# A change to a kernel

A Trainium2 kernel in raw Bass. Each change is traced through the code before it is run; then its result is given, and at the end why.

## The inputs

From the reference program:

~~~python
kernel_name = 'mk_adj_resnorm_d1_adj_r2_98479e'
_drawn_inputs = setup_inputs
def setup_inputs(seed: int=0):
    np.random.seed(seed)
    _w = jnp.asarray
    def _rec_inputs():
        import jax
        import jax.numpy as jnp
        _gk = jax.random.key(seed)
        x = 7.22e-05 + 1 * jax.random.normal(jax.random.fold_in(_gk, 1), (128, 64, 256), jnp.float32)
        _a = jax.random.bernoulli(jax.random.fold_in(_gk, 2), 0.125, (64, 64))
        adj = _a.astype(jnp.int32)
        return (x, adj)
    x, adj = _rec_inputs()
    def _L0_gnn_setup():
        import jax, jax.numpy as jnp
        import numpy as np
        LEAKY_ALPHA = 0.01
        NEG_INF = -1000000000.0
        LN_EPS = 1e-05
        def _gat_heads(x, adj, W, a):
            O = W.shape[-1]
            Wh = jnp.einsum('bnf,hfo->bhno', x, W)
            f1 = jnp.einsum('bhno,ho->bhn', Wh, a[:, :O])
            f2 = jnp.einsum('bhno,ho->bhn', Wh, a[:, O:])
            e = f1[:, :, :, None] + f2[:, :, None, :]
            e = jnp.where(e > 0, e, LEAKY_ALPHA * e)
            e = jnp.where(adj[None, None] > 0, e, NEG_INF)
            attn = jax.nn.softmax(e, axis=-1)
            return jnp.einsum('bhnm,bhmo->bhno', attn, Wh)
        key = jax.random.key(seed)
        ks = jax.random.split(key, 10)
        B, N, F_in, F_hid, H, F_out, D_ff = (8, 1024, 256, 256, 4, 256, 256)
        s = 0.05
        return {'enc_inputs': jax.random.normal(ks[0], (B, N, F_in), jnp.float32), 'adj': jax.random.randint(ks[1], (N, N), 0, 2, jnp.int32), 'W_heads': jax.random.normal(ks[2], (H, F_in, F_hid), jnp.float32) * s, 'a_heads': jax.random.normal(ks[3], (H, 2 * F_hid), jnp.float32) * s, 'W_out': jax.random.normal(ks[4], (H * F_hid, F_out), jnp.float32) * s, 'a_out': jax.random.normal(ks[5], (2 * F_out,), jnp.float32) * s, 'w1': jax.random.normal(ks[6], (F_out, D_ff), jnp.float32) * s, 'b1': jnp.zeros((D_ff,), jnp.float32), 'w2': jax.random.normal(ks[7], (D_ff, F_out), jnp.float32) * s, 'b2': jnp.zeros((F_out,), jnp.float32), 'ln_gamma': jnp.ones((F_out,), jnp.float32), 'ln_beta': jnp.zeros((F_out,), jnp.float32)}
    _L0_gnn_all = _L0_gnn_setup()
    _L0_gnn_in = {k: v for k, v in _L0_gnn_all.items() if k in ('W_heads', 'a_heads', 'W_out', 'a_out', 'w1', 'b1', 'w2', 'b2', 'ln_gamma', 'ln_beta')}
    del _L0_gnn_all
    return {'x': x, 'adj': adj, 'L0_gnn_W_heads': _L0_gnn_in['W_heads'], 'L0_gnn_a_heads': _L0_gnn_in['a_heads'], 'L0_gnn_W_out': _L0_gnn_in['W_out'], 'L0_gnn_a_out': _L0_gnn_in['a_out'], 'L0_gnn_w1': _L0_gnn_in['w1'], 'L0_gnn_b1': _L0_gnn_in['b1'], 'L0_gnn_w2': _L0_gnn_in['w2'], 'L0_gnn_b2': _L0_gnn_in['b2'], 'L0_gnn_ln_gamma': _L0_gnn_in['ln_gamma'], 'L0_gnn_ln_beta': _L0_gnn_in['ln_beta']}
def setup_inputs(seed=0):
    import zlib
    import numpy as np
    out = dict(_drawn_inputs(seed))
    spreads = {'L0_gnn_b1': (0.0, 0.1),
     'L0_gnn_b2': (0.0, 0.1),
     'L0_gnn_ln_gamma': (1.0, 0.2),
     'L0_gnn_ln_beta': (0.0, 0.1)}
    factors = {}
    for name, (base, spread) in spreads.items():
        noise = np.random.default_rng([zlib.crc32(name.encode()), seed]).standard_normal(out[name].shape)
        drawn = base * np.exp(spread * noise) if base else spread * noise
        out[name] = jnp.asarray(drawn.astype(out[name].dtype))
    for name, factor in factors.items():
        out[name] = (out[name] * factor).astype(out[name].dtype)
    return out
~~~

## The kernel

This version passes the check below. Parts that the changes do not touch are left out, as marked.

~~~python
from contextlib import ExitStack
import numpy as np
import concourse.bass as bass
from concourse import mybir
F32 = mybir.dt.float32
F32R = mybir.dt.float32r
BF16 = mybir.dt.bfloat16
I32 = mybir.dt.int32
ALU = mybir.AluOpType
ACT = mybir.ActivationFunctionType
X = mybir.AxisListType.X
P = 128
T = 4
BIG = float(2.0 ** 100)
ALPHA = 0.01
EPS = 1e-5
def build(nc, x, adj, W_heads, a_heads, W_out, a_out, w1, b1, w2, b2, ln_gamma, ln_beta, out):
    B, N, F = x.shape
    HD, _, O = W_heads.shape
    FT, OT = F // P, O // P
    KT = HD * OT
    GROUPS = B * N // (P * T)
    ROWS = P * T
    WC = O + 2
# ... lines 25 to 30 stand in the diff
        def sb(name, shape, dt=F32):
            return ctx.enter_context(nc.sbuf_tensor(name, [P] + shape, dt))[:]
        def sem(name):
            return ctx.enter_context(nc.semaphore(name))
        ident = sb("ident", [P])
# ... lines 36 to 42 stand in the diff
        mask_b = sb("mask_b", [2, HD, N], BF16)
        half = sb("half", [T])
        W_hi, W_lo = sb("W_hi", [FT, HD, O], F32R), sb("W_lo", [FT, HD, O], F32R)
        Wo_hi, Wo_lo = sb("Wo_hi", [KT, WC], F32R), sb("Wo_lo", [KT, WC], F32R)
        w1_hi, w1_lo = sb("w1_hi", [OT, O], F32R), sb("w1_lo", [OT, O], F32R)
        w2_hi, w2_lo = sb("w2_hi", [OT, O], F32R), sb("w2_lo", [OT, O], F32R)
        score_w = sb("score_w", [FT, 2, HD])
# ... lines 50 to 63 stand in the diff
        h_full = [h_work[:, i * OT * ROWS:(i + 1) * OT * ROWS].rearrange("p (o n) -> p o n", o=OT) for i in range(2)]
# ... lines 65 to 77 stand in the diff
        spare = sb("spare", [1])
        st1, mv1 = sb("st1", [T, 6]), sb("mv1", [T, 2])
# ... lines 80 to 111 stand in the diff
        h_min = sem("h_min")
        hh_done, hl_done = sem("hh_done"), sem("hl_done")
        w_done, w_hi_s, w_lo_s = sem("w_done"), sem("w_hi_s"), sem("w_lo_s")
        g12_out, diag2_ready = sem("g12_out"), sem("diag2_ready")
        s2_done, sm2, exp2 = sem("s2_done"), sem("sm2"), sem("exp2")
        pt2_done, pt2_hi, pt2_lo = sem("pt2_done"), sem("pt2_hi"), sem("pt2_lo")
        o_done, o_expd, o_min, o_elu = sem("o_done"), sem("o_expd"), sem("o_min"), sem("o_elu")
        oh_done, ol_done = sem("oh_done"), sem("ol_done")
        h1_done, h1_relu = sem("h1_done"), sem("h1_relu")
        h1h_done, h1l_done = sem("h1h_done"), sem("h1l_done")
        ff_done = sem("ff_done")
        ln1, ln1_pow, ln1_norm = sem("ln1"), sem("ln1_pow"), sem("ln1_norm")
        xr_loaded, resid = sem("xr_loaded"), sem("resid")
        ln2, ln2_pow, ln2_norm = sem("ln2"), sem("ln2_pow"), sem("ln2_norm")
# ... lines 126 to 178 stand in the diff
                load_xr(p - 1)
            periods(sp, period)
            sp.wait_ge(stored, 16 * GROUPS)
        @block.gpsimd
        def _(pool):
            g_ = nc.gpsimd
            g_.memset(ident, 0.0).then_inc(s_const, 1)
            pool.wait_ge(s_const, 1)
# ... lines 187 to 217 stand in the diff
                if h == 0 and later(g):
                    pool.wait_ge(w_done, 2 * g)
                pool.wait_ge(h_elu, 4 * g + h + 1)
                pool.wait_ge(hh_done, 4 * g + h + 1)
                g_.tensor_sub(h_lo[:, h], h_full[h % 2], h_hi[:, h].bitcast(F32)).then_inc(hl_done, 1)
            def o_low(g):
# ... lines 224 to 229 left out
                g_.tensor_sub(o_lo, o_full, o_hi.bitcast(F32)).then_inc(ol_done, 1)
            def inverse_root(g, ln, mv_eps, rs, done):
# ... lines 232 to 234 left out
                g_.tensor_tensor(rs, mv_eps, half, ALU.pow).then_inc(done, 1)
            def residual(g):
                if not has(g):
                    return
                pool.wait_ge(xr_loaded, 16 * (g + 1))
                g_.tensor_add(xr, xr, beta_sb.unsqueeze(1).broadcast_to([P, T, O])).then_inc(resid, 1)
# ... lines 241 to 288 stand in the diff
                act.wait_ge(sm2, 9 * g + 6)
                s_.activation(e2, e2, ACT.Exp).then_inc(exp2, 1)
            def pt_high(g, u):
                if not has(g):
                    return
                act.wait_ge(pt_done, 2 * g + u + 1)
                if u == 0 and later(g):
                    act.wait_ge(y_done, 4 * g)
                copy(att1T_hi[:, 2 * u:2 * u + 2].rearrange("p t h n -> p t (h n)"), light[u]).then_inc(pt_hi, 1)
            def y_high(g, t):
                if not has(g):
                    return
                act.wait_ge(y_done, 4 * g + t + 1)
                if t == 0 and later(g):
                    act.wait_ge(h_done, 4 * g)
                copy(Y_hi[:, :, :, t].rearrange("p f h n -> p (f h) n"),
                     heavy[t % 2].rearrange("p f (h n) -> p (f h) n", n=P)).then_inc(y_hi, 1)
            def h_exps(g, h):
# ... lines 307 to 311 left out
                s_.activation(h_full[h % 2], heavy[h % 2], ACT.Exp).then_inc(h_expd, 1)
            def h_high(g, h):
# ... lines 314 to 318 left out
                copy(h_hi[:, h], h_full[h % 2]).then_inc(hh_done, 1)
# ... lines 320 to 333 left out
            def o_exps(g):
# ... lines 335 to 337 left out
                if later(g):
                    act.wait_ge(ol_done, g)
                s_.activation(o_full, light[1], ACT.Exp).then_inc(o_expd, 1)
            def o_high(g):
# ... lines 342 to 346 left out
                copy(o_hi, o_full).then_inc(oh_done, 1)
            def h1_act(g):
# ... lines 349 to 354 left out
                s_.activation(h1_full[:, 1], light[1][:, 1], ACT.Relu, bias=b1_sb[:, 1:2]).then_inc(h1_relu, 1)
# ... lines 356 to 358 left out
                copy(h1_hi, h1_full).then_inc(h1h_done, 1)
            def norm(dst, src, rs, nm, done):
                for t in range(T):
                    last = s_.activation(dst[:, t], src[:, t], ACT.Identity, bias=nm[:, t:t + 1], scale=rs[:, t:t + 1])
                last.then_inc(done, 1)
            def norm_1(g):
# ... lines 365 to 367 left out
                if later(g):
                    act.wait_ge(resid, 3 * g)
                norm(yn, tiles(light[1], O), rs1, nm1, ln1_norm)
            def norm_2(g):
# ... lines 372 to 378 stand in the diff
                h_high(p, 0)
                h_exps(p, 1)
                exp_2(p - 1)
# ... lines 382 to 390 left out
                h_high(p, 3)
                y_high(p + 1, 1)
                o_exps(p - 1)
# ... lines 394 to 403 stand in the diff
        @block.vector
        def _(dve):
            v_ = nc.vector
            setup = [0]
            def link(ins):
                setup[0] += 1
                ins.then_inc(s_setup, 1)
# ... lines 411 to 459 stand in the diff
                    dve.wait_ge(read, g)
                J = e.shape[1]
                own_b = own.unsqueeze(2).broadcast_to([P, J, N])
                v_.reduce_max(mx, psum, axis=X).then_inc(sm, 1)
# ... lines 464 to 467 left out
                v_.scalar_tensor_tensor(e, e, ALPHA, e, ALU.mult, ALU.max).then_inc(sm, 1)
                dve.wait_ge(sm, 9 * g + 3)
                v_.scalar_tensor_tensor(ml, mx, ALPHA, mx, ALU.mult, ALU.max).then_inc(sm, 1)
                dve.wait_ge(sm, 9 * g + 5)
                v_.tensor_sub(e, e, ml.unsqueeze(2).broadcast_to([P, J, N])).then_inc(sm, 1)
            def softmax(g, exp, sm, e, z, att, transposed, n):
                dve.wait_ge(exp, g + 1)
                J = e.shape[1]
                v_.reduce_sum(z, e, axis=X).then_inc(sm, 1)
                dve.wait_ge(sm, 9 * g + 7)
                v_.reciprocal(z, z).then_inc(sm, 1)
# ... lines 479 to 487 stand in the diff
            def row(ap):
                return ap.rearrange("p t h -> p (t h)")
            def scores_1(g):
                if has(g):
                    scores(g, s_done, sm1, tiles(light[0], HD * N).rearrange("p t (h m) -> p (t h) m", m=N),
# ... lines 493 to 499 stand in the diff
                           g12[:, :, 0:1].rearrange("p t c -> p (t c)"), e2, mx2, ml2, exp2)
            def softmax_2(g):
                if has(g):
                    softmax(g, exp2, sm2, e2, z2, att2, pt2_done, 1)
            def pt_low(g, u):
# ... lines 505 to 507 left out
                if u == 0 and later(g):
                    dve.wait_ge(y_done, 4 * g)
                hi, lo = ((a[:, 2 * u:2 * u + 2].rearrange("p t h n -> p t (h n)")) for a in (att1T_hi, att1T_lo))
                v_.tensor_sub(lo, light[u], hi.bitcast(F32)).then_inc(pt_lo, 1)
            def y_low(g, t):
# ... lines 513 to 517 left out
                hi, lo = (a[:, :, :, t].rearrange("p f h n -> p (f h) n") for a in (Y_hi, Y_lo))
                v_.tensor_sub(lo, heavy[t % 2].rearrange("p f (h n) -> p (f h) n", n=P), hi.bitcast(F32)
                              ).then_inc(y_lo, 1)
            def h_finish(g, h):
# ... lines 522 to 525 left out
                v_.tensor_scalar(full, full, 1.0, -1.0, ALU.min, ALU.add).then_inc(h_min, 1)
                dve.wait_ge(h_min, 4 * g + h + 1)
                v_.tensor_max(full, heavy[h % 2], full).then_inc(h_elu, 1)
            def w_low(g, u):
                if not has(g):
                    return
                dve.wait_ge(w_hi_s, 2 * g + u + 1)
                if u == 0 and later(g):
# ... lines 534 to 542 stand in the diff
                dve.wait_ge(pt2_hi, g + 1)
                if later(g):
                    dve.wait_ge(o_done, g)
                v_.tensor_sub(att2T_lo.rearrange("p t n -> p (t n)"), light[1][:, 0],
                              att2T_hi.rearrange("p t n -> p (t n)").bitcast(F32)).then_inc(pt2_lo, 1)
            def o_finish(g):
# ... lines 549 to 551 left out
                v_.tensor_scalar(o_full, o_full, 1.0, -1.0, ALU.min, ALU.add).then_inc(o_min, 1)
                dve.wait_ge(o_min, g + 1)
                v_.tensor_max(o_full, light[1], o_full).then_inc(o_elu, 1)
            def h1_low(g):
# ... lines 556 to 560 left out
                v_.tensor_sub(h1_lo, h1_full, h1_hi.bitcast(F32)).then_inc(h1l_done, 1)
            def stats(g, ln, src, st, mv, ve):
                for t in range(T):
                    last = v_.bn_stats(st[:, t], src[:, t])
                last.then_inc(ln, 1)
                dve.wait_ge(ln, 4 * g + 1)
                v_.memset(spare, 0.0)
                for t in range(T):
                    last = v_.bn_aggr(mv[:, t], st[:, t])
                last.then_inc(ln, 1)
                dve.wait_ge(ln, 4 * g + 2)
                v_.tensor_scalar(ve.unsqueeze(2), mv[:, :, 1:2], EPS, None, ALU.add).then_inc(ln, 1)
# ... lines 573 to 576 left out
            def stats_1(g):
                if has(g):
# ... lines 579 to 581 left out
                    stats(g, ln1, tiles(light[1], O), st1, mv1, ve1)
# ... lines 583 to 585 left out
            def stats_2(g):
                if has(g):
# ... lines 588 to 594 stand in the diff
            def period(p):
                shift_1(p - 2)
# ... lines 597 to 611 left out
                scores_1(p + 2)
                w_low(p, 0)
                softmax_1(p + 2)
                h1_low(p - 1)
                stats_2(p - 2)
# ... lines 617 to 623 stand in the diff
            def three(out_, pairs, first=True, last=True):
                n = len(pairs)
                for i, ((ahi, alo), (bhi, blo)) in enumerate(pairs):
                    mm(out_, ahi, bhi, start=first and i == 0, stop=False)
                    mm(out_, ahi, blo, start=False, stop=False)
                    ins = mm(out_, alo, bhi, start=False, stop=last and i == n - 1)
                return ins
            pe.wait_ge(s_front, 1)
# ... lines 632 to 648 stand in the diff
                                 score_w[:, ft].rearrange("p w h -> p (w h)"), start=ft == 0, stop=ft == FT - 1)
                ins.then_inc(f_done, 1)
# ... lines 651 to 679 stand in the diff
                        pe.wait_ge(h_elu, 4 * (g - 1) + 3 + t)
# ... lines 681 to 689 stand in the diff
                    return
                if h == 0:
# ... lines 692 to 698 stand in the diff
                    o = slice(ot * P, (ot + 1) * P)
                    ins = three(heavy[h % 2][:, ot],
                                [((W_hi[:, ft, h, o], W_lo[:, ft, h, o]),
                                  (Y_hi[:, ft, h].rearrange("p t n -> p (t n)"), Y_lo[:, ft, h].rearrange("p t n -> p (t n)")))
                                 for ft in range(FT)])
                ins.then_inc(h_done, 1)
            def project(g, u):
# ... lines 706 to 713 left out
                for t in range(2 * u, 2 * u + 2):
                    n = slice(t * P, (t + 1) * P)
                    ins = three(heavy[u][:, t - 2 * u, 0:WC],
                                [((h_hi[:, k // OT, k % OT, n], h_lo[:, k // OT, k % OT, n]), (Wo_hi[:, k], Wo_lo[:, k]))
                                 for k in range(KT)])
                ins.then_inc(w_done, 1)
# ... lines 720 to 731 stand in the diff
                    return
                pe.wait_ge(sm2, 9 * g + 9)
                if has(g + 2):
                    pe.wait_ge(pt_lo, 2 * (g + 2) + 2)
                elif later(g):
                    pe.wait_ge(ln1_norm, g)
                for t in range(T):
                    ins = nc.tensor.transpose(light[1][:, 0, t * P:(t + 1) * P], att2[:, t], ident)
                ins.then_inc(pt2_done, 1)
            def attend_2(g):
# ... lines 742 to 745 left out
                for t in range(T):
                    n = slice(t * P, (t + 1) * P)
                    for ot in range(OT):
                        o = slice(ot * P, (ot + 1) * P)
                        ins = three(light[1][:, ot, n], [((wh_hi[:, t, o], wh_lo[:, t, o]), (att2T_hi[:, t], att2T_lo[:, t]))])
                ins.then_inc(o_done, 1)
            def ffn_in(g):
                if not has(g):
                    return
                pe.wait_ge(ol_done, g + 1)
                for ft in range(OT):
                    f = slice(ft * P, (ft + 1) * P)
                    ins = three(light[1][:, ft], [((w1_hi[:, ot, f], w1_lo[:, ot, f]), (o_hi[:, ot], o_lo[:, ot]))
                                                  for ot in range(OT)])
                ins.then_inc(h1_done, 1)
            def ffn_out(g):
# ... lines 762 to 764 left out
                ps = tiles(light[1], O)
                for t in range(T):
                    n = slice(t * P, (t + 1) * P)
                    mm(ps[:, t], ones_b, b2_rows, start=True, stop=False)
                    three(ps[:, t], [((h1_hi[:, ft, n], h1_lo[:, ft, n]), (w2_hi[:, ft], w2_lo[:, ft])) for ft in range(OT)],
                          first=False, last=False)
                    for ot in range(OT):
                        o = slice(ot * P, (ot + 1) * P)
                        mm(ps[:, t, o], o_hi[:, ot, n], ident_r, start=False, stop=False)
                        ins = mm(ps[:, t, o], o_lo[:, ot, n], ident_r, start=False, stop=ot == OT - 1)
# ... lines 775 to 781 stand in the diff
                head(p, 2)
                att_transpose(p + 1, 0)
# ... lines 784 to 801 left out
def kernel(**inputs):
# ... lines 803 to 812 left out
    shape = inputs["x"].shape
# ... lines 814 to 816 left out
~~~

## The check

Each version is built for the chip and then run in the instruction-level simulator with its race detector on. The run must end, and the outputs must be finite and agree with the reference within bounds. A version can fail by a data race, a semaphore race, a deadlock, NaN or inf, wrong values, a read of memory that it has not written, or a refusal by the build. The simulator fills memory that was never written with NaN and refuses most reads of bytes that still belong to an earlier tile. The race detector takes semaphore waits and drains, with what follows from them, as order. Queue order serves between TensorE's matmuls and transposes, except in the row-tile case below; on another engine it does not order a compute instruction's write after an earlier compute instruction's read, whatever the distance. It also counts as data races, when nothing orders them, two engines on one PSUM bank and 32-partition quadrant, reads included; two matmuls from different row tiles of one tiling mode into one bank and quadrant; and two Pool instructions in which different Q7 cores both read or both write the same 16 partitions, the cores being counted from each operand's start partition. A wait on an engine's compute instruction covers its earlier compute instructions. Most reads of SBUF or PSUM bytes last written under another tensor's name are refused, padding included.

## Change 1, to the kernel above

~~~diff
--- before.py
+++ after.py
@@ -25,6 +25,8 @@
     assert N * 2 == P and F == O == 256 and HD == 4
     x_rows = x.rearrange("b n f -> (b n) f")
     out_rows = out.rearrange("b n f -> (b n) f")
+    def graphs(g):
+        return x[bass.ds(g * 2 * T, 2 * T)].rearrange("b m f -> m b f")
     def rows(ap, g):
         return ap[bass.ds(g * ROWS, ROWS), :].rearrange("(t p) f -> p t f", p=P)
     with ExitStack() as ctx:
@@ -36,7 +38,7 @@
         ident_r = sb("ident_r", [P], F32R)
         ident_b = sb("ident_b", [P], BF16)
         ident64 = sb("ident64", [N])
-        block_ones = sb("block_ones", [P])
+        block_ones = sb("block_ones", [P], F32R)
         ones_b = sb("ones_b", [P], BF16)
         adj_sb = sb("adj_sb", [N], I32)
         mask64 = sb("mask64", [N])
@@ -50,14 +52,16 @@
         b1_sb = sb("b1_sb", [OT])
         b2_rows = sb("b2_rows", [O], BF16)
         gamma_sb, beta_sb = sb("gamma_sb", [O]), sb("beta_sb", [O])
-        x_sb = sb("x_sb", [T, F])
-        x_hi, x_lo = sb("x_hi", [T, F], F32R), sb("x_lo", [T, F], F32R)
+        x_sb = sb("x_sb", [2 * T, F])
+        x_split = sb("x_split", [2 * T, F], F32R)
         f12 = sb("f12", [2, T, HD])
-        score_work = sb("score_work", [2, T * HD * N])
-        diag, e1 = (score_work[:, i].rearrange("p (t h m) -> p t h m", t=T, h=HD) for i in range(2))
-        xT = score_work[:, 1].rearrange("p (f n) -> p f n", f=FT)
+        f2_hi, f2_lo = sb("f2_hi", [T, HD], F32R), sb("f2_lo", [T, HD])
+        diag = sb("diag", [2, T, HD, N], F32R)
+        score_work = sb("score_work", [3, T * HD * N])
+        e1 = score_work[:, 0].rearrange("p (t h m) -> p t h m", t=T, h=HD)
+        att1 = score_work[:, 1:3].rearrange("p i k -> p (i k)").rearrange("p (t h d m) -> p t h d m", t=T, h=HD, d=2)
+        xT = score_work[:, 0].rearrange("p (f n) -> p f n", f=FT)
         mx1, ml1, z1 = sb("mx1", [T, HD]), sb("ml1", [T, HD]), sb("z1", [T, HD])
-        att1 = sb("att1", [T, HD, P])
         att1T_hi, att1T_lo = sb("att1T_hi", [T, HD, P], F32R), sb("att1T_lo", [T, HD, P], F32R)
         Y_hi, Y_lo = sb("Y_hi", [FT, HD, T, P], F32R), sb("Y_lo", [FT, HD, T, P], F32R)
         h_work = sb("h_work", [max(2 * OT * ROWS, KT * WC)])
@@ -65,13 +69,14 @@
         h_hi, h_lo = sb("h_hi", [HD, OT, ROWS], F32R), sb("h_lo", [HD, OT, ROWS], F32R)
         wh_hi, wh_lo = sb("wh_hi", [T, O], F32R), sb("wh_lo", [T, O], F32R)
         g12 = sb("g12", [T, 2])
-        diag2 = sb("diag2", [T, N])
-        e2 = sb("e2", [T, N])
+        g2_hi, g2_lo = sb("g2_hi", [T], F32R), sb("g2_lo", [T])
+        diag2 = diag.rearrange("p i t h m -> p (i t h m)")[:, 0:2 * T * N].rearrange("p (i t m) -> p i t m", i=2, t=T)
+        e2 = score_work[:, 0, 0:T * N].rearrange("p (t m) -> p t m", m=N)
         mx2, ml2, z2 = sb("mx2", [T]), sb("ml2", [T]), sb("z2", [T])
         att2 = sb("att2", [T, P])
         att2T_hi, att2T_lo = sb("att2T_hi", [T, P], F32R), sb("att2T_lo", [T, P], F32R)
-        o_work = sb("o_work", [2, OT, ROWS])
-        o_full, h1_full = o_work[:, 0], o_work[:, 1]
+        o_full = sb("o_full", [OT, ROWS])
+        h1_full = o_full
         o_hi, o_lo = sb("o_hi", [OT, ROWS], F32R), sb("o_lo", [OT, ROWS], F32R)
         h1_hi, h1_lo = (a.rearrange("p t h n -> p (t h n)")[:, 0:OT * ROWS].rearrange("p (o n) -> p o n", o=OT)
                         for a in (att1T_hi, att1T_lo))
@@ -80,32 +85,36 @@
         rs1, nm1, ve1 = sb("rs1", [T]), sb("nm1", [T]), sb("ve1", [T])
         st2, mv2 = sb("st2", [T, 6]), sb("mv2", [T, 2])
         rs2, nm2, ve2 = sb("rs2", [T]), sb("nm2", [T]), sb("ve2", [T])
-        tail_work = sb("tail_work", [2, T, O])
-        yn, res = tail_work[:, 0], tail_work[:, 1]
+        yn = sb("yn", [T, O])
         xr = sb("xr", [T, F])
-        a_sb = score_work.rearrange("p i (h w o) -> p (i h) w o", w=2, o=O)
-        Wh_raw = o_work.rearrange("p a o n -> p (a o n)").rearrange("p (t h o) -> p t h o", t=FT, h=HD)
+        a_sb = score_work[:, 0:2].rearrange("p i (h w o) -> p (i h) w o", w=2, o=O)
+        Wh_raw = [yn, o_full.rearrange("p o n -> p (o n)").rearrange("p (h o) -> p h o", h=HD)]
         Wo_raw = h_work[:, 0:KT * WC].rearrange("p (k c) -> p k c", c=WC)
-        prod = res
         w12_raw = yn.rearrange("p (i k) o -> p i k o", i=2)
         ao_sb, b2_sb, b2_r = xr[:, 0:2], xr[:, 2], xr[:, 3]
-        b2_p = res.rearrange("p t o -> p (t o)").bitcast(BF16)[:, 0:3 * O].rearrange("p (i o) -> p i o", i=3)
+        b2_p = sb("b2_p", [O], BF16)
         heavy = [ctx.enter_context(nc.psum_tensor(f"heavy{i}", [P, 2, 512], F32))[:] for i in range(2)]
         light = [ctx.enter_context(nc.psum_tensor(f"light{i}", [P, 2, 512], F32))[:] for i in range(2)]
+        product = [heavy[i // 4].rearrange("p b (c o) -> p (b c) o", o=O)[:, i % 4] for i in range(8)]
         def tiles(ap, c):
             return ap.rearrange("p b (u c) -> p (b u) c", c=c)
-        s_load = sem("s_load")
+        s_load_front, s_load = sem("s_load_front"), sem("s_load")
+        s_load_w12 = sem("s_load_w12")
+        s_adj = sem("s_adj")
         s_const = sem("s_const")
         s_setup = sem("s_setup")
+        s_front = sem("s_front")
+        s_wo = sem("s_wo")
+        s_wcopy = sem("s_wcopy")
         s_weights = sem("s_weights")
-        s_front = sem("s_front")
-        s_wcopy = sem("s_wcopy")
+        s_b2 = sem("s_b2")
         x_loaded = sem("x_loaded")
-        xh_done, x_split = sem("xh_done"), sem("x_split")
+        xh_done, xs_done = sem("xh_done"), sem("xs_done")
         xt_done, xt_out = sem("xt_done"), sem("xt_out")
         f_done, f_out = sem("f_done"), sem("f_out")
         diag_ready = sem("diag_ready")
         s_done, sm1, exp1 = sem("s_done"), sem("sm1"), sem("exp1")
+        att_twice = sem("att_twice")
         pt_done, pt_hi, pt_lo = sem("pt_done"), sem("pt_hi"), sem("pt_lo")
         y_done, y_hi, y_lo = sem("y_done"), sem("y_hi"), sem("y_lo")
         h_done, h_expd, h_elu = sem("h_done"), sem("h_expd"), sem("h_elu")
@@ -126,53 +135,55 @@
         stored = sem("stored")
         block = ctx.enter_context(nc.Block())
         LAST = GROUPS - 1
-        LOADS = 0
         def has(g):
             return not isinstance(g, int) or 0 <= g <= LAST
         def later(g):
             return not isinstance(g, int) or g > 0
-        def periods(eng, period):
-            for p in range(-2, 3):
+        def periods(eng, period, first=-2):
+            for p in range(first, 3):
                 period(p)
             with eng.Fori(3, GROUPS - 2) as p:
                 period(p)
             for p in range(GROUPS - 2, GROUPS + 2):
                 period(p)
-        N_LOADS = 13
         @block.sync
         def _(sp):
-            sp.dma_start(a_sb, a_heads.rearrange("h (w o) -> h w o", w=2).partition_broadcast(P)).then_inc(s_load, 16)
+            sp.dma_start(a_sb, a_heads.rearrange("h (w o) -> h w o", w=2).partition_broadcast(P)).then_inc(s_load_front, 16)
             for ft in range(FT):
-                sp.dma_start(Wh_raw[:, ft], W_heads[:, ft * P:(ft + 1) * P, :].rearrange("h p o -> p h o")).then_inc(s_load, 16)
+                sp.dma_start(Wh_raw[ft], W_heads[:, ft * P:(ft + 1) * P, :].rearrange("h p o -> p h o")).then_inc(s_load_front, 16)
+            for d in range(2):
+                sp.dma_start(x_sb[d * N:(d + 1) * N], graphs(0)).then_inc(x_loaded, 16)
             for b in range(2):
-                sp.dma_start(adj_sb[b * N:(b + 1) * N], adj).then_inc(s_load, 16)
+                sp.dma_start(adj_sb[b * N:(b + 1) * N], adj).then_inc(s_adj, 16)
             sp.dma_start(ao_sb, a_out.rearrange("(w o) -> w o", w=2).partition_broadcast(P)).then_inc(s_load, 16)
             sp.dma_start(Wo_raw[:, :, 0:O], W_out.rearrange("(k p) o -> p k o", p=P)).then_inc(s_load, 16)
-            for i, w in enumerate((w1, w2)):
-                sp.dma_start(w12_raw[:, i], w.rearrange("(k p) o -> p k o", p=P)).then_inc(s_load, 16)
             sp.dma_start(b1_sb, b1.rearrange("(t p) -> p t", p=P), allow_slow_non_contiguous=True).then_inc(s_load, 16)
             for dst, src in ((b2_sb, b2), (gamma_sb, ln_gamma), (beta_sb, ln_beta)):
                 sp.dma_start(dst, src.partition_broadcast(P)).then_inc(s_load, 16)
+            sp.wait_ge(s_weights, 2)
+            sp.wait_ge(s_front, 2)
+            for i, w in enumerate((w1, w2)):
+                sp.dma_start(w12_raw[:, i], w.rearrange("(k p) o -> p k o", p=P)).then_inc(s_load_w12, 16)
             def load_x(g):
-                if not has(g):
-                    return
-                if later(g):
-                    sp.wait_ge(x_split, g)
-                    sp.wait_ge(xt_done, g)
-                sp.dma_start(x_sb, rows(x_rows, g)).then_inc(x_loaded, 16)
+                if not has(g) or (isinstance(g, int) and g == 0):
+                    return
+                sp.wait_ge(xs_done, g)
+                sp.wait_ge(xt_done, g)
+                for d in range(2):
+                    sp.dma_start(x_sb[d * N:(d + 1) * N], graphs(g)).then_inc(x_loaded, 16)
             def load_xr(g):
                 if not has(g):
                     return
                 if later(g):
-                    sp.wait_ge(resid, 3 * g)
+                    sp.wait_ge(stored, 16 * g)
                 else:
-                    sp.wait_ge(s_weights, 1)
+                    sp.wait_ge(s_b2, 1)
                 sp.dma_start(xr, rows(x_rows, g)).then_inc(xr_loaded, 16)
             def store(g):
                 if not has(g):
                     return
                 sp.wait_ge(ln2_norm, g + 1)
-                sp.dma_start(rows(out_rows, g), res).then_inc(stored, 16)
+                sp.dma_start(rows(out_rows, g), xr).then_inc(stored, 16)
             def period(p):
                 load_x(p + 2)
                 store(p - 2)
@@ -187,31 +198,42 @@
             g_.affine_select(out=ident, in_=ident, compare_op=ALU.not_equal, fill=1.0, base=0,
                              pattern=[[-1, P]], channel_multiplier=1).then_inc(s_const, 1)
             pool.wait_ge(s_front, 1)
+            def low_part(lo, raw, hi, n):
+                pool.wait_ge(s_wcopy, n)
+                g_.tensor_sub(lo, raw, hi.bitcast(F32)).then_inc(s_weights, 1)
             def split_x(g):
                 if not has(g):
                     return
-                if later(g):
-                    pool.wait_ge(y_done, 4 * g)
                 pool.wait_ge(xh_done, g + 1)
-                g_.tensor_sub(x_lo, x_sb, x_hi.bitcast(F32)).then_inc(x_split, 1)
+                if has(g - 3):
+                    pool.wait_ge(ol_done, g - 2)
+                elif g > 0:
+                    pool.wait_ge(diag_ready, 2 * (g + 1))
+                else:
+                    pool.wait_ge(s_weights, 2)
+                s = slice(N, P)
+                g_.tensor_sub(x_split[s], x_sb[s], x_split[s].bitcast(F32)).then_inc(xs_done, 1)
+                pool.wait_ge(xs_done, g + 1)
             def spread_f2(g):
                 if not has(g):
                     return
-                pool.wait_ge(f_out, g + 1)
                 if later(g):
                     pool.wait_ge(s_done, g)
-                g_.tensor_mul(diag.rearrange("p t h m -> p (t h) m"),
-                              ident64.unsqueeze(1).broadcast_to([P, T * HD, N]),
-                              f12[:, 1].rearrange("p t h -> p (t h)").unsqueeze(2).broadcast_to([P, T * HD, N])
-                              ).then_inc(diag_ready, 1)
+                for i, f2 in enumerate((f2_hi.bitcast(F32), f2_lo)):
+                    pool.wait_ge(f_out, 3 * g + 2 + i)
+                    g_.tensor_mul(diag[:, i].rearrange("p t h m -> p (t h) m"),
+                                  ident64.unsqueeze(1).broadcast_to([P, T * HD, N]),
+                                  f2.rearrange("p t h -> p (t h)").unsqueeze(2).broadcast_to([P, T * HD, N])
+                                  ).then_inc(diag_ready, 1)
             def spread_g2(g):
                 if not has(g):
                     return
-                pool.wait_ge(g12_out, 2 * (g + 1))
                 if later(g):
                     pool.wait_ge(s2_done, g)
-                g_.tensor_mul(diag2, ident64.unsqueeze(1).broadcast_to([P, T, N]),
-                              g12[:, :, 1:2].broadcast_to([P, T, N])).then_inc(diag2_ready, 1)
+                for i, g2 in enumerate((g2_hi.bitcast(F32), g2_lo)):
+                    pool.wait_ge(g12_out, 4 * g + 3 + i)
+                    g_.tensor_mul(diag2[:, i], ident64.unsqueeze(1).broadcast_to([P, T, N]),
+                                  g2.unsqueeze(2).broadcast_to([P, T, N])).then_inc(diag2_ready, 1)
             def h_low(g, h):
                 if not has(g):
                     return
@@ -241,48 +263,61 @@
                 pool.wait_ge(ln1_norm, g + 1)
                 g_.tensor_mul(yn, yn, gamma_sb.unsqueeze(1).broadcast_to([P, T, O])).then_inc(resid, 1)
                 pool.wait_ge(resid, 3 * g + 2)
-                if later(g):
-                    pool.wait_ge(stored, 16 * g)
-                g_.tensor_add(res, yn, xr).then_inc(resid, 1)
+                g_.tensor_add(xr, yn, xr).then_inc(resid, 1)
             def period(p):
                 for h in range(HD):
                     h_low(p, h)
                 spread_f2(p + 2)
                 o_low(p - 1)
-                split_x(p + 2)
+                if isinstance(p, int) and p == -2:
+                    low_part(w1_lo, w12_raw[:, 0], w1_hi, 3)
+                    low_part(w2_lo, w12_raw[:, 1], w2_hi, 4)
+                    low_part(Wo_lo, Wo_raw, Wo_hi, 5)
+                else:
+                    split_x(p + 2)
                 residual(p - 2)
                 inverse_root(p - 2, ln2, ve2, rs2, ln2_pow)
                 spread_g2(p)
                 inverse_root(p - 1, ln1, ve1, rs1, ln1_pow)
+            for ft in range(FT):
+                low_part(W_lo[:, ft], Wh_raw[ft], W_hi[:, ft], ft + 1)
+            split_x(0)
             periods(pool, period)
         @block.scalar
         def _(act):
             s_ = nc.scalar
             def copy(dst, src):
                 return s_.activation(dst, src, ACT.Copy)
-            act.wait_ge(s_load, 16 * N_LOADS)
-            copy(W_hi, Wh_raw).then_inc(s_wcopy, 1)
-            copy(w1_hi, w12_raw[:, 0]).then_inc(s_wcopy, 1)
-            copy(w2_hi, w12_raw[:, 1]).then_inc(s_wcopy, 1)
+            act.wait_ge(s_load_front, 16 * 3)
+            for ft in range(FT):
+                copy(W_hi[:, ft], Wh_raw[ft]).then_inc(s_wcopy, 1)
             def x_high(g):
                 if not has(g):
                     return
                 if later(g):
                     act.wait_ge(y_done, 4 * g)
-                act.wait_ge(x_loaded, 16 * (g + 1))
-                copy(x_hi, x_sb).then_inc(xh_done, 1)
+                act.wait_ge(x_loaded, 32 * (g + 1))
+                copy(x_split, x_sb).then_inc(xh_done, 1)
             def xt_copy(g):
                 if not has(g):
                     return
                 act.wait_ge(xt_done, g + 1)
                 if later(g):
                     act.wait_ge(f_done, g)
+                else:
+                    act.wait_ge(s_front, 2)
                 copy(xT, light[0]).then_inc(xt_out, 1)
             def exp_1(g):
                 if not has(g):
                     return
                 act.wait_ge(sm1, 9 * g + 6)
                 s_.activation(e1, e1, ACT.Exp).then_inc(exp1, 1)
+            def repeat_att(g):
+                if not has(g):
+                    return
+                act.wait_ge(sm1, 9 * g + 9)
+                a = att1.rearrange("p t h d m -> p (t h) d m")
+                copy(a[:, :, 1], a[:, :, 0]).then_inc(att_twice, 1)
             def exp_2(g):
                 if not has(g):
                     return
@@ -372,7 +407,8 @@
                 if not has(g):
                     return
                 act.wait_ge(ln2, 4 * g + 4)
-                norm(res, res, rs2, nm2, ln2_norm)
+                norm(xr, xr, rs2, nm2, ln2_norm)
+            x_high(0)
             def period(p):
                 h_exps(p, 0)
                 norm_1(p - 2)
@@ -394,10 +430,18 @@
                 y_high(p + 1, 2)
                 o_high(p - 1)
                 y_high(p + 1, 3)
-                x_high(p + 2)
+                if isinstance(p, int) and p == -2:
+                    act.wait_ge(s_load_w12, 16 * 2)
+                    copy(w1_hi, w12_raw[:, 0]).then_inc(s_wcopy, 1)
+                    copy(w2_hi, w12_raw[:, 1]).then_inc(s_wcopy, 1)
+                    act.wait_ge(s_wo, 1)
+                    copy(Wo_hi, Wo_raw).then_inc(s_wcopy, 1)
+                else:
+                    x_high(p + 2)
                 w_high(p, 0)
                 exp_1(p + 2)
                 h1_act(p - 1)
+                repeat_att(p + 2)
                 w_high(p, 1)
                 norm_2(p - 2)
             periods(act, period)
@@ -411,49 +455,60 @@
                 dve.wait_ge(s_setup, setup[0])
             v_.memset(half, -0.5)
             v_.memset(ones_b, 1.0)
-            v_.memset(att1, 0.0)
             v_.memset(att2, 0.0)
             v_.memset(b2_rows, 0.0)
-            link(v_.memset(block_ones, 0.0))
-            v_.memset(block_ones[0:N, 0:N], 1.0)
-            v_.memset(block_ones[N:P, N:P], 1.0)
+            ones = block_ones.bitcast(F32)
+            link(v_.memset(ones, 0.0))
+            v_.memset(ones[0:N, 0:N], 1.0)
+            v_.memset(ones[N:P, N:P], 1.0)
             dve.wait_ge(s_const, 2)
-            dve.wait_ge(s_load, 16 * N_LOADS)
             v_.tensor_copy(ident_r, ident)
             v_.tensor_copy(ident_b, ident)
-            v_.tensor_scalar(mask64, adj_sb, 0.0, BIG, ALU.is_gt, ALU.mult)
-            link(v_.tensor_add(ident64, ident[:, 0:N], ident[:, N:P]))
-            v_.tensor_scalar(mask_b.rearrange("p u h m -> p (u h) m"), mask64.unsqueeze(1).broadcast_to([P, 2 * HD, N]), -BIG, None, ALU.add)
+            v_.tensor_add(ident64, ident[:, 0:N], ident[:, N:P]).then_inc(s_front, 1)
+            dve.wait_ge(s_load_front, 16 * 3)
             for ft in range(FT):
+                for h in range(HD):
+                    for w in range(2):
+                        last = v_.tensor_tensor_reduce(out=product[2 * h + w], in0=Wh_raw[ft][:, h], in1=a_sb[:, h, w],
+                                                       scale=1.0, scalar=0.0, op0=ALU.mult, op1=ALU.add,
+                                                       accum_out=score_w[:, ft, w, h:h + 1])
+                if ft == 0:
+                    link(last)
+            last.then_inc(s_front, 1)
+            def mask():
+                dve.wait_ge(s_adj, 16 * 2)
+                link(v_.tensor_scalar(mask64, adj_sb, 0.0, BIG, ALU.is_gt, ALU.mult))
+                v_.tensor_scalar(mask_b.rearrange("p u h m -> p (u h) m"), mask64.unsqueeze(1).broadcast_to([P, 2 * HD, N]),
+                                 -BIG, None, ALU.add).then_inc(s_front, 1)
+            def score_columns():
+                dve.wait_ge(s_load, 16 * 6)
                 for w in range(2):
-                    link(v_.tensor_mul(prod, Wh_raw[:, ft], a_sb[:, :, w]))
-                    link(v_.reduce_sum(score_w[:, ft, w], prod, axis=X))
-            v_.engine_nop().then_inc(s_front, 1)
-            for w in range(2):
-                for k in range(0, KT, T):
-                    link(v_.tensor_mul(prod, Wo_raw[:, k:k + T, 0:O], ao_sb[:, w:w + 1].broadcast_to([P, T, O])))
-                    link(v_.reduce_sum(Wo_raw[:, k:k + T, O + w:O + w + 1].rearrange("p k c -> p (k c)"), prod, axis=X))
-            link(v_.tensor_copy(Wo_hi, Wo_raw))
-            v_.tensor_sub(Wo_lo, Wo_raw, Wo_hi.bitcast(F32))
-            link(v_.tensor_copy(b2_p[:, 0], b2_sb))
-            link(v_.tensor_sub(b2_r, b2_sb, b2_p[:, 0]))
-            link(v_.tensor_copy(b2_p[:, 1], b2_r))
-            link(v_.tensor_sub(b2_r, b2_r, b2_p[:, 1]))
-            link(v_.tensor_copy(b2_p[:, 2], b2_r))
-            for i in range(3):
-                v_.tensor_copy(b2_rows[32 * i:32 * i + 1], b2_p[32 * i:32 * i + 1, i])
-            dve.wait_ge(s_wcopy, 3)
-            v_.tensor_sub(W_lo, Wh_raw, W_hi.bitcast(F32))
-            v_.tensor_sub(w1_lo, w12_raw[:, 0], w1_hi.bitcast(F32))
-            v_.tensor_sub(w2_lo, w12_raw[:, 1], w2_hi.bitcast(F32)).then_inc(s_weights, 1)
+                    for k in range(KT):
+                        last = v_.tensor_tensor_reduce(out=product[k], in0=Wo_raw[:, k, 0:O], in1=ao_sb[:, w], scale=1.0,
+                                                       scalar=0.0, op0=ALU.mult, op1=ALU.add,
+                                                       accum_out=Wo_raw[:, k, O + w:O + w + 1])
+                    if w == 0:
+                        link(last)
+                last.then_inc(s_wo, 1)
+            def b2_parts():
+                for i in range(3):
+                    link(v_.tensor_copy(b2_p, b2_r if i else b2_sb))
+                    last = v_.tensor_copy(b2_rows[32 * i:32 * i + 1], b2_p[32 * i:32 * i + 1])
+                    if i < 2:
+                        link(v_.tensor_sub(b2_r, b2_r if i else b2_sb, b2_p))
+                last.then_inc(s_b2, 1)
             def f_copy(g):
                 if not has(g):
                     return
                 dve.wait_ge(f_done, g + 1)
                 if later(g):
-                    dve.wait_ge(diag_ready, g)
+                    dve.wait_ge(diag_ready, 2 * g)
                 v_.tensor_copy(f12, light[0][:, 0, 0:T * 2 * HD].rearrange("p (t w h) -> p w t h", w=2, h=HD)
                                ).then_inc(f_out, 1)
+                dve.wait_ge(f_out, 3 * g + 1)
+                v_.tensor_copy(f2_hi, f12[:, 1]).then_inc(f_out, 1)
+                dve.wait_ge(f_out, 3 * g + 2)
+                v_.tensor_sub(f2_lo, f12[:, 1], f2_hi.bitcast(F32)).then_inc(f_out, 1)
             def scores(g, done, sm, psum, own, e, mx, ml, read):
                 dve.wait_ge(done, g + 1)
                 if later(g):
@@ -479,9 +534,10 @@
                 dve.wait_ge(sm, 9 * g + 8)
                 if later(g):
                     dve.wait_ge(transposed, n * g)
-                for b in range(2):
-                    s = slice(b * N, (b + 1) * N)
-                    last = v_.tensor_mul(att[s, :, s], e[s], z[s].unsqueeze(2).broadcast_to([N, J, N]))
+                halves = [(slice(0, P), slice(0, N))] if att.shape[2] == N else \
+                    [(slice(b * N, (b + 1) * N),) * 2 for b in range(2)]
+                for s, c in halves:
+                    last = v_.tensor_mul(att[s, :, c], e[s], z[s].unsqueeze(2).broadcast_to([s.stop - s.start, J, N]))
                 last.then_inc(sm, 1)
             def flat(ap):
                 return ap.rearrange("p t h m -> p (t h) m")
@@ -493,7 +549,7 @@
                            row(f12[:, 0]), flat(e1), row(mx1), row(ml1), exp1)
             def softmax_1(g):
                 if has(g):
-                    softmax(g, exp1, sm1, flat(e1), row(z1), flat(att1), pt_done, 2)
+                    softmax(g, exp1, sm1, flat(e1), row(z1), att1.rearrange("p t h d m -> p (t h) d m")[:, :, 0], pt_done, 2)
             def scores_2(g):
                 if has(g):
                     scores(g, s2_done, sm2, light[0][:, 0, 0:T * N].rearrange("p (t m) -> p t m", m=N),
@@ -534,9 +590,15 @@
                     dve.wait_ge(o_done, g)
                 t = slice(2 * u, 2 * u + 2)
                 v_.tensor_sub(wh_lo[:, t], heavy[u][:, :, 0:O], wh_hi[:, t].bitcast(F32)).then_inc(w_lo_s, 1)
-                if u == 0 and later(g):
-                    dve.wait_ge(diag2_ready, g)
                 v_.tensor_copy(g12[:, t], heavy[u][:, :, O:WC]).then_inc(g12_out, 1)
+                if u == 1:
+                    g2 = g12[:, :, 1:2].rearrange("p t c -> p (t c)")
+                    if later(g):
+                        dve.wait_ge(diag2_ready, 2 * g)
+                    dve.wait_ge(g12_out, 4 * g + 2)
+                    v_.tensor_copy(g2_hi, g2).then_inc(g12_out, 1)
+                    dve.wait_ge(g12_out, 4 * g + 3)
+                    v_.tensor_sub(g2_lo, g2, g2_hi.bitcast(F32)).then_inc(g12_out, 1)
             def pt2_low(g):
                 if not has(g):
                     return
@@ -588,7 +650,7 @@
                     dve.wait_ge(resid, 3 * g + 3)
                     if later(g):
                         dve.wait_ge(ln2_norm, g)
-                    stats(g, ln2, res, st2, mv2, ve2)
+                    stats(g, ln2, xr, st2, mv2, ve2)
             def shift_2(g):
                 if has(g):
                     shift(g, ln2, ln2_pow, mv2, rs2, nm2)
@@ -617,7 +679,13 @@
                 w_low(p, 1)
                 shift_2(p - 2)
                 stats_1(p - 1)
-            periods(dve, period)
+            mask()
+            f_copy(0)
+            score_columns()
+            scores_1(0)
+            b2_parts()
+            softmax_1(0)
+            periods(dve, period, first=-1)
         @block.tensor
         def _(pe):
             mm = nc.tensor.matmul
@@ -632,17 +700,21 @@
             def x_transpose(g):
                 if not has(g):
                     return
-                pe.wait_ge(x_loaded, 16 * (g + 1))
+                pe.wait_ge(x_loaded, 32 * (g + 1))
                 if has(g - 1):
                     pe.wait_ge(pt_lo, 2 * (g - 1) + 1)
-                for t in range(T):
+                mm(light[0][:, 0, 0:2], ident_b, ident_b[:, 0:2], start=True, stop=True)
+                for b in range(2 * T):
                     for ft in range(FT):
-                        ins = nc.tensor.transpose(light[0][:, ft, t * P:(t + 1) * P], x_sb[:, t, ft * P:(ft + 1) * P], ident)
+                        ins = nc.tensor.transpose(light[0][:, ft, b * N:(b + 1) * N], x_sb[0:N, b, ft * P:(ft + 1) * P],
+                                                  ident[0:N, 0:N])
                 ins.then_inc(xt_done, 1)
             def score_terms(g):
                 if not has(g):
                     return
                 pe.wait_ge(xt_out, g + 1)
+                if not later(g):
+                    pe.wait_ge(s_front, 2)
                 for t in range(T):
                     for ft in range(FT):
                         ins = mm(light[0][:, 0, t * 2 * HD:(t + 1) * 2 * HD], xT[:, ft, t * P:(t + 1) * P],
@@ -651,29 +723,33 @@
             def score_spread(g):
                 if not has(g):
                     return
-                pe.wait_ge(diag_ready, g + 1)
+                if not later(g):
+                    pe.wait_ge(s_front, 3)
+                pe.wait_ge(diag_ready, 2 * (g + 1))
                 for u in range(2):
                     mm(light[0][:, u], ident_b, mask_b.rearrange("p u h m -> p (u h m)"), start=True, stop=False)
-                    ins = mm(light[0][:, u], block_ones, diag[:, 2 * u:2 * u + 2].rearrange("p t h m -> p (t h m)"),
-                             start=False, stop=True)
+                    for i in range(2):
+                        ins = mm(light[0][:, u], block_ones, diag[:, i, 2 * u:2 * u + 2].rearrange("p t h m -> p (t h m)"),
+                                 start=False, stop=i == 1)
                 ins.then_inc(s_done, 1)
             def att_transpose(g, u):
                 if not has(g):
                     return
                 if u == 0:
-                    pe.wait_ge(sm1, 9 * g + 9)
+                    pe.wait_ge(att_twice, g + 1)
                     if has(g - 2):
                         pe.wait_ge(sm2, 9 * (g - 2) + 2)
                 elif has(g - 3):
                     pe.wait_ge(ln1_norm, g - 2)
                 for t in range(2 * u, 2 * u + 2):
                     for h in range(HD):
-                        ins = nc.tensor.transpose(light[u][:, t - 2 * u, h * P:(h + 1) * P], att1[:, t, h], ident)
+                        twice = att1[:, t, h].rearrange("p d m -> p (d m)")
+                        ins = nc.tensor.transpose(light[u][:, t - 2 * u, h * P:(h + 1) * P], twice, ident)
                 ins.then_inc(pt_done, 1)
             def attend(g, t):
                 if not has(g):
                     return
-                pe.wait_ge(x_split, g + 1)
+                pe.wait_ge(xs_done, g + 1)
                 pe.wait_ge(pt_lo, 2 * g + t // 2 + 1)
                 if t < 2:
                     if has(g - 1):
@@ -681,9 +757,12 @@
                 else:
                     pe.wait_ge(y_lo, 4 * g + t - 1)
                 for ft in range(FT):
-                    f = slice(ft * P, (ft + 1) * P)
-                    ins = three(heavy[t % 2][:, ft], [((x_hi[:, t, f], x_lo[:, t, f]),
-                                (att1T_hi[:, t].rearrange("p h n -> p (h n)"), att1T_lo[:, t].rearrange("p h n -> p (h n)")))])
+                    for b in range(2):
+                        n = slice(b * N, (b + 1) * N)
+                        ps = heavy[t % 2][:, ft].rearrange("p (h n) -> p h n", n=P)[:, :, n]
+                        xs = x_split[:, 2 * t + b, ft * P:(ft + 1) * P]
+                        mm(ps, xs, att1T_hi[:, t, :, n], start=True, stop=False)
+                        ins = mm(ps, xs, att1T_lo[:, t, :, n], start=False, stop=True)
                 ins.then_inc(y_done, 1)
             def head(g, h):
                 if not has(g):
@@ -692,7 +771,7 @@
                     pe.wait_ge(y_lo, 4 * g + 4)
                 if h < 2:
                     if has(g - 1):
-                        pe.wait_ge(g12_out, 2 * (g - 1) + h + 1)
+                        pe.wait_ge(g12_out, 4 * (g - 1) + h + 1)
                 else:
                     pe.wait_ge(h_elu, 4 * g + h - 1)
                 for ot in range(OT):
@@ -720,12 +799,13 @@
             def score_spread_2(g):
                 if not has(g):
                     return
-                pe.wait_ge(diag2_ready, g + 1)
+                pe.wait_ge(diag2_ready, 2 * (g + 1))
                 if has(g + 2):
                     pe.wait_ge(sm1, 9 * (g + 2) + 2)
                 ps = light[0][:, 0, 0:T * N]
                 mm(ps, ident_b, mask_b[:, 0].rearrange("p h m -> p (h m)"), start=True, stop=False)
-                ins = mm(ps, block_ones, diag2.rearrange("p t m -> p (t m)"), start=False, stop=True)
+                for i in range(2):
+                    ins = mm(ps, block_ones, diag2[:, i].rearrange("p t m -> p (t m)"), start=False, stop=i == 1)
                 ins.then_inc(s2_done, 1)
             def att2_transpose(g):
                 if not has(g):
@@ -775,7 +855,9 @@
                 ins.then_inc(ff_done, 1)
             def period(p):
                 if isinstance(p, int) and p == 0:
-                    pe.wait_ge(s_weights, 1)
+                    pe.wait_ge(s_weights, 5)
+                if isinstance(p, int) and p == 1:
+                    pe.wait_ge(s_b2, 1)
                 head(p, 0)
                 score_spread_2(p - 1)
                 head(p, 1)
~~~

### Trace

1. Hunks in order.
 - `graphs(g)`: a DRAM view, [64, 8, 256].
 - `block_ones` becomes F32R. `x_sb` and `x_split` become [8, 256] over two partition halves. New: `f2_hi/lo`, `g2_hi/lo`. `diag` gets a hi/lo index and also holds `diag2`. `score_work` row 0 holds `e1`, `xT`, `e2`; rows 1-2 hold `att1`. `h1_full` is `o_full`; `res` becomes `xr`; `Wh_raw` sits in `yn` and `o_full`; `product` is in `heavy`.
 - Semaphores: the load semaphore is split up, and `s_wo`, `s_b2`, `xs_done`, `att_twice` are new.
 - Sync: new load order; `load_xr` waits on `stored`.
 - Pool: `low_part`, half-partition `split_x`, two-part spreads, `xr` in place.
 - ACT: `repeat_att`, late weight copies.
 - DVE: fused setup, `first=-1`, 3 `f_out` and 4 `g12_out` per group.
 - PE: 64-row transposes, F32R scores, two-graph `attend`, new start-up waits.

2. Space: `x_sb` +4 KiB, `diag` with `score_work` +12, `att1` −8, `diag2` and `e2` −2, `o_work` −4, `tail_work` −4, small names under 1. There is no net growth.

3. Does `attend` still compute the same sum? `copy(x_split, x_sb)` rounds both halves, and Pool replaces partitions 64-127 by the remainder. `att1[t,h,d,m]` with d=1 copied from d=0 transposes to rows (d,m). Contracting 128 rows gives (hi+lo)·att, once with `att1T_hi` and once with `att1T_lo`. For t=0, b=1, columns 64-127 of each head meet graph 1. The second `start=True` clears bits over the bank, but b=0 has already finished its two matmuls. The PSUM page of the Trainium skill says such a clear leaves data intact, so b=0 survives.

4. Pool on `x_split[64:128]` counts cores from partition 64, so Pool neighbours need waits. Neighbour before: for g=0 it is `low_part` 2, met by `s_weights, 2`; g=1 and g=2 follow `spread_f2(g)`, met by `diag_ready, 2 * (g + 1)`; for g≥3 it is `o_low(g-3)`, whose completion makes `ol_done` g-2. Neighbour after: `xs_done, g + 1`. Both sides close for g=0, 1, 2, 3 and the loop.

5. Input loads. `x_loaded` reaches 32 per group and readers wait for 32(g+1). The next loads start after `xs_done` and `xt_done`, which imply that ACT, Pool and PE have read `x_sb`. The two DMAs sharing the semaphore are both needed by each wait, so no partial count can pass it.

6. Setup aliases.
 - `a_sb` covers rows 0-1; `xt_copy(0)` waits `s_front, 2`. On DVE, the wait in `mask()`'s `link` covers the product reads before `e1` and `att1` are written.
 - `w12_raw` overwrites `Wh_raw[0]`; sync first waits `s_weights, 2` and `s_front, 2`, covering ACT, Pool and DVE readers.
 - `s_load` has six DMAs (ao, Wo, b1, b2, gamma, beta), matching 16*6; front has three; w12 two; adj two.
 - `product` [k] is rewritten only after a link. PE first uses `heavy` in `attend(0)` behind `pt_lo`, later on DVE.
 - `b2_p` is rewritten after the linked `tensor_sub` that follows its row copy. `load_xr(0)` waits `s_b2`.
 - `Wo_raw` lies under `h_work`; PE waits `s_weights, 5` before `head(0, 0)`, so Pool has read it before `h_exps`.

7. Can start-up deadlock? DVE runs `f_copy(0)` before `score_columns`, whose `s_wo` ACT awaits in period -2. `f_copy(0)` needs `xt_copy(0)`. The printed ACT lines from `h_high(p, 3)` to the end hold no `xt_copy`, nor do the first ones, so it lies in the left-out middle, ahead of the `s_wo` wait. The cycle does not exist. DVE skipping p=-2 loses nothing in print: `f_copy`, `scores_1`, `softmax_1` for group 0 are called by hand.

8. Diagonals. `spread_f2(p+2)` overwrites `diag2` of p-1: it waits `f_out`, from `score_terms(p+2)`, behind `x_transpose(p+2)` and so `pt_lo` of p+1; PE's `att_transpose(p+1, 0)` that feeds it comes after `score_spread_2(p-1)`. `spread_g2(p)` overwrites `diag` of p+2: it waits `g12_out` 4p+3, made by `w_low(p, 1)`, after `scores_1(p+2)` saw `s_done`. Both are ordered.

9. Counts. `f_out`: 3g+1, 3g+2, 3g+3, with Pool at 3g+2 and 3g+3. `g12_out`: 4g+1 to 4g+4; `head` uses 4(g-1)+h+1, the two evacuations. `f2` is rewritten after `diag_ready` 2g, `g2` after `diag2_ready` 2g. The removed `g12` wait: Pool no longer reads `g12`, and DVE's earlier reads precede `s2_done` of that group, which `scores_2` waits for.

10. `att1` reuse: `softmax_1(g)` waits `pt_done` 2g, and those transposes waited `att_twice`, covering ACT's read of d=0. `repeat_att(g)` follows `sm1` 9g+9, hence the same wait. ACT's `w_high(p, 0)` and `exp_1(p+2)` precede `repeat_att(p+2)`, so DVE can reach `softmax_1(p+2)`.

11. `o_full` as `h1_full`: `h1_act` follows `ffn_in`, which waits `ol_done`. The next `o_exps` follows `o_done`; `pt2_low` on DVE comes a period after `h1_low`, and `attend_2` needs its output, though its own wait lines are left out. `xr`: residual, norm and store are chained by `resid`, `ln2`, `ln2_norm`; `load_xr(g)` waits `stored` 16g, exactly the store of g-1 issued just before.

12. `e2` inside `xT`: does `xt_copy(p+2)` wait for `softmax_2(p-1)` to read `e2`? It follows `pt_lo` of p+1 through `x_transpose`; the place of `softmax_2` against `pt_low` on DVE is in left-out lines. ACT prints `exp_2(p-1)` early in the period. Not decidable in print. In the other direction, `scores_2(p)` follows DVE's own waits in `w_low(p, 1)`, after `softmax_1(p+2)`.

13. Operands. `block_ones` is filled by memset through `bitcast(F32)`; 0 and 1 are exact in any format, and whether the builder wants a rounding producer the Trainium skill does not say. The 64-row transposes use one row position, partition 0, so no second row tile appears. The dummy matmul writes bank 0 after the same `pt_lo` wait and is overwritten. `tensor_tensor_reduce` writes 4-byte PSUM from SBUF inputs, legal for VectorE. Score sums keep hi and lo parts, so precision holds.

14. Weighing: every printed suspicion closes. The riskiest new access is `xT` over `e2`, ordered through `pt_lo` if `softmax_2` precedes it. Next are Pool's half-partition writes, closed by the waits before them that step 4 names and by `pool.wait_ge(xs_done, g + 1)` after them. The forecast is that it passes.

Verdict before the run: it passes the check (chance of passing: 73 in 100).

### Result

The version passed the check.

## Why change 1 passed

A near version failed with a data race:

~~~text
RaceCondition: Single-core race (core 0)
WRITE(yn) without proper synchronization with prior op READ(yn) which is DVE instruction #13, but this WRITE is only synchronized with DVE instructions through #10. The current op is SDMA packets on HWDGE queue of SP (qSPDynamicHW) engines 0,1,2,3,4,5,6,7,8,9,10,11,12,13,14,15 (#13 on engine 0).
[cut]
~~~

From that version to this one:

~~~diff
--- before.py
+++ after.py
@@ -162,4 +162,5 @@
                 sp.dma_start(dst, src.partition_broadcast(P)).then_inc(s_load, 16)
             sp.wait_ge(s_weights, 2)
+            sp.wait_ge(s_front, 2)
             for i, w in enumerate((w1, w2)):
                 sp.dma_start(w12_raw[:, i], w.rearrange("(k p) o -> p k o", p=P)).then_inc(s_load_w12, 16)
@@ -207,5 +208,5 @@
                 if has(g - 3):
                     pool.wait_ge(ol_done, g - 2)
-                elif has(g - 2) or g > 0:
+                elif g > 0:
                     pool.wait_ge(diag_ready, 2 * (g + 1))
                 else:
~~~

The easiest place to break is the reuse of `yn` during setup. `Wh_raw = [yn, ...]` puts the first half of `W_heads` there, and `w12_raw` is a view of the same `yn`. The later load `sp.dma_start(w12_raw[:, i], ...)` therefore overwrites bytes that ACT copies, Pool subtracts from and DVE multiplies.

`sp.wait_ge(s_weights, 2)` covers two of these readers. Pool's two `low_part` calls have finished, and each waited for ACT's copy. It says little about DVE, because Pool's only link to it there is `pool.wait_ge(s_front, 1)`, raised by the `ident64` add. Counted from 1 with the `wait_ge` lines left aside, that add is the tenth printed DVE instruction, which fits the message's "only synchronized with DVE instructions through #10".

The eight `tensor_tensor_reduce` over `Wh_raw[0]` follow it, so #13 is likely one of them. The writing DMA is likely the `w1` load; the message gives `yn`, the SP queue and a packet number, not the line.

`sp.wait_ge(s_front, 2)` closes the gap: the second increment sits on the last product of `ft=1`, and a wait on an engine's compute instruction covers its earlier compute instructions. That rule comes from the check. The `elif` edit is inert: for g = 0, 1 and 2 both conditions choose the same branch, and later groups take `has(g - 3)`.

On a chip. No chip run of this version is shown, and a pass in the simulator leaves that open.

The trace in hindsight. The forecast was right, and step 6 decided it: it names `w12_raw` over `Wh_raw[0]` and says `s_weights, 2` and `s_front, 2` cover the ACT, Pool and DVE readers.

Step 14 is false at "every printed suspicion closes". Step 12 had left `xT` over `e2` "Not decidable in print", and step 14 itself closes it only "if `softmax_2` precedes it". It ranked that access riskiest, while the near version broke at `yn`. Step 9 leaves out one reader of `g12`: `scores_2` takes it as `own` after its wait for `s2_done`, so that wait does not cover this read; the later `dve.wait_ge(sm, 9 * g + 5)` does.

Step 7's place for `xt_copy`, step 11's `o_exps` after `o_done` and `pt2_low` after `h1_low`, and step 12's `softmax_2` order rested on left-out lines. The pass settles that no deadlock or race arises there in the simulator, and that the build accepts the `block_ones` memset from step 13.

To carry over. When a setup buffer is reloaded under another view, list every engine that reads the old contents and check that the load waits for the last read of each; a wait on one engine's result covers another only as far as that engine itself waited.
